# Attention mix: two stationary operands and output banks merged into one; order of the PE steps in some edge stages

A Trainium2 kernel in raw Bass, reviewed for correctness before it was run.

## The reference

~~~python
import numpy as np
import jax
import jax.numpy as jnp
def _softmax(x, axis=-1):
    return jax.nn.softmax(x, axis=axis)
def _gelu(x):
    return jax.nn.gelu(x, approximate=True)
def _silu(x):
    return jax.nn.silu(x)
def _sigmoid(x):
    return jax.nn.sigmoid(x)
def _layernorm(x, axis=-1, eps=1e-05):
    m = jnp.mean(x, axis=axis, keepdims=True)
    v = jnp.var(x, axis=axis, keepdims=True)
    return (x - m) / jnp.sqrt(v + eps)
def _scatter_add(tgt, idx, src, axis=0):
    return tgt.at[idx].add(src)
def _segment_sum(src, seg, n):
    return jax.ops.segment_sum(src, seg, n)
kernel_name = 'mk_gnn_preln_d4_gnn_r64_570b59'
def setup_inputs(seed: int=0):
    np.random.seed(seed)
    _w = jnp.asarray
    def _rec_inputs():
        import jax
        import jax.numpy as jnp
        _gk = jax.random.key(seed)
        x = -0.000202 + 1 * jax.random.normal(jax.random.fold_in(_gk, 1), (100000, 64), jnp.float32)
        src = jax.random.randint(jax.random.fold_in(_gk, 2), (25000,), 0, 100000, jnp.int32)
        dst = jax.random.randint(jax.random.fold_in(_gk, 3), (25000,), 0, 100000, jnp.int32)
        _o = jnp.argsort(dst, stable=True)
        src = src[_o]
        dst = dst[_o]
        edge_attr_32 = -9.77346e-05 + 0.999888 * jax.random.normal(jax.random.fold_in(_gk, 12), (25000, 32), jnp.float32)
        return (x, src, dst, edge_attr_32)
    x, src, dst, edge_attr_32 = _rec_inputs()
    def _L0_gnn_setup():
        import jax, jax.numpy as jnp
        import numpy as np
        N_NODES = 100000
        N_EDGES = 25000
        N_FEAT = 64
        E_FEAT = 32
        OUT_FEAT = 64
        def _xavier_normal(key, shape, gain):
            fan_out, fan_in = shape
            std = gain * np.sqrt(2.0 / (fan_in + fan_out))
            return jax.random.normal(key, shape, dtype=jnp.float32) * std
        key = jax.random.key(seed)
        ks = jax.random.split(key, 9)
        d_cat = 2 * N_FEAT + E_FEAT
        n_feat = jax.random.normal(ks[0], (N_NODES, N_FEAT), dtype=jnp.float32)
        e_feat = jax.random.normal(ks[1], (N_EDGES, E_FEAT), dtype=jnp.float32)
        src = jax.random.randint(ks[2], (N_EDGES,), 0, N_NODES, dtype=jnp.int32)
        dst = jax.random.randint(ks[3], (N_EDGES,), 0, N_NODES, dtype=jnp.int32)
        gain = np.sqrt(2.0)
        bound_msg = 1.0 / np.sqrt(d_cat)
        return {'n_feat': n_feat, 'e_feat': e_feat, 'src': src, 'dst': dst, 'W_msg_w': jax.random.uniform(ks[4], (OUT_FEAT, d_cat), jnp.float32, -bound_msg, bound_msg), 'W_msg_b': jax.random.uniform(ks[5], (OUT_FEAT,), jnp.float32, -bound_msg, bound_msg), 'W_w': _xavier_normal(ks[6], (2 * OUT_FEAT, d_cat), gain), 'W_b': jax.random.uniform(ks[7], (2 * OUT_FEAT,), jnp.float32, -bound_msg, bound_msg), 'a': _xavier_normal(ks[8], (2 * OUT_FEAT, 1), gain)}
    _L0_gnn_all = _L0_gnn_setup()
    _L0_gnn_in = {k: v for k, v in _L0_gnn_all.items() if k in ('W_msg_w', 'W_msg_b', 'W_w', 'W_b', 'a')}
    del _L0_gnn_all
    def _L1_gnn_setup():
        import jax, jax.numpy as jnp
        import numpy as np
        N_NODES = 100000
        N_EDGES = 25000
        D = 64
        key = jax.random.key(seed)
        k1, k2, k3, k4 = jax.random.split(key, 4)
        feat = jax.random.normal(k1, (N_NODES, D), dtype=jnp.float32)
        src = jax.random.randint(k2, (N_EDGES,), 0, N_NODES, dtype=jnp.int32)
        dst = jax.random.randint(k3, (N_EDGES,), 0, N_NODES, dtype=jnp.int32)
        bound = 1.0 / np.sqrt(D)
        fc_w = jax.random.uniform(k4, (D, D), dtype=jnp.float32, minval=-bound, maxval=bound)
        fc_b = jnp.zeros((D,), dtype=jnp.float32)
        return {'feat': feat, 'src': src, 'dst': dst, 'fc_w': fc_w, 'fc_b': fc_b}
    _L1_gnn_all = _L1_gnn_setup()
    _L1_gnn_in = {k: v for k, v in _L1_gnn_all.items() if k in ('fc_w', 'fc_b')}
    del _L1_gnn_all
    def _L2_gnn_setup():
        import jax, jax.numpy as jnp
        import numpy as np
        N_NODES = 50000
        N_EDGES = 12500
        D = 64
        def gcn_conv(x, W, b, src, dst, norm, num_nodes):
            h = x @ W
            msg = h[src] * norm[:, None]
            out = jax.ops.segment_sum(msg, dst, num_segments=num_nodes)
            return out + b
        key = jax.random.key(seed)
        k1, k2, k3, k4 = jax.random.split(key, 4)
        x = jax.random.normal(k1, (N_NODES, D), dtype=jnp.float32)
        edge_index = jax.random.randint(k2, (2, N_EDGES), 0, N_NODES, dtype=jnp.int64)
        W1 = jax.random.normal(k3, (D, D), dtype=jnp.float32) / np.sqrt(D)
        b1 = jnp.zeros((D,), dtype=jnp.float32)
        W2 = jax.random.normal(k4, (D, D), dtype=jnp.float32) / np.sqrt(D)
        b2 = jnp.zeros((D,), dtype=jnp.float32)
        return {'x': x, 'edge_index': edge_index, 'W1': W1, 'b1': b1, 'W2': W2, 'b2': b2}
    _L2_gnn_all = _L2_gnn_setup()
    _L2_gnn_in = {k: v for k, v in _L2_gnn_all.items() if k in ('W1', 'b1', 'W2', 'b2')}
    del _L2_gnn_all
    def _L3_gnn_setup():
        import jax, jax.numpy as jnp
        import numpy as np
        N_NODES = 100000
        def gcn_conv(x, src, dst, W, b):
            n = x.shape[0]
            xw = x @ W
            deg = jax.ops.segment_sum(jnp.ones_like(dst, dtype=xw.dtype), dst, num_segments=n)
            dinv = jnp.where(deg > 0, jax.lax.rsqrt(deg), 0.0)
            norm = dinv[src] * dinv[dst]
            out = jax.ops.segment_sum(norm[:, None] * xw[src], dst, num_segments=n)
            return out + b
        key = jax.random.key(seed)
        k1, k2, k3, k4, k5, k6 = jax.random.split(key, 6)
        d = 64
        E = 25000
        x = jax.random.normal(k1, (N_NODES, d), dtype=jnp.float32)
        edge_index = jax.random.randint(k2, (2, E), 0, N_NODES, dtype=jnp.int64)
        s = 1.0 / np.sqrt(d)
        W1 = jax.random.normal(k3, (d, d), dtype=jnp.float32) * s
        b1 = jax.random.normal(k4, (d,), dtype=jnp.float32) * 0.01
        W2 = jax.random.normal(k5, (d, d), dtype=jnp.float32) * s
        b2 = jax.random.normal(k6, (d,), dtype=jnp.float32) * 0.01
        return {'x': x, 'edge_index': edge_index, 'W1': W1, 'b1': b1, 'W2': W2, 'b2': b2}
    _L3_gnn_all = _L3_gnn_setup()
    _L3_gnn_in = {k: v for k, v in _L3_gnn_all.items() if k in ('W1', 'b1', 'W2', 'b2')}
    del _L3_gnn_all
    return {'x': x, 'src': src, 'dst': dst, 'edge_attr_32': edge_attr_32, 'L0_gnn_W_msg_w': _L0_gnn_in['W_msg_w'], 'L0_gnn_W_msg_b': _L0_gnn_in['W_msg_b'], 'L0_gnn_W_w': _L0_gnn_in['W_w'], 'L0_gnn_W_b': _L0_gnn_in['W_b'], 'L0_gnn_a': _L0_gnn_in['a'], 'L1_gnn_fc_w': _L1_gnn_in['fc_w'], 'L1_gnn_fc_b': _L1_gnn_in['fc_b'], 'L2_gnn_W1': _L2_gnn_in['W1'], 'L2_gnn_b1': _L2_gnn_in['b1'], 'L2_gnn_W2': _L2_gnn_in['W2'], 'L2_gnn_b2': _L2_gnn_in['b2'], 'L3_gnn_W1': _L3_gnn_in['W1'], 'L3_gnn_b1': _L3_gnn_in['b1'], 'L3_gnn_W2': _L3_gnn_in['W2'], 'L3_gnn_b2': _L3_gnn_in['b2']}
def reference(x, src, dst, edge_attr_32, L0_gnn_W_msg_w, L0_gnn_W_msg_b, L0_gnn_W_w, L0_gnn_W_b, L0_gnn_a, L1_gnn_fc_w, L1_gnn_fc_b, L2_gnn_W1, L2_gnn_b1, L2_gnn_W2, L2_gnn_b2, L3_gnn_W1, L3_gnn_b1, L3_gnn_W2, L3_gnn_b2):
    import jax
    import jax.numpy as jnp
    def _L0_gnn_ref(n_feat, e_feat, src, dst, W_msg_w, W_msg_b, W_w, W_b, a):
        import jax, jax.numpy as jnp
        import numpy as np
        N_NODES = 100000
        N_EDGES = 25000
        N_FEAT = 64
        E_FEAT = 32
        OUT_FEAT = 64
        def _xavier_normal(key, shape, gain):
            fan_out, fan_in = shape
            std = gain * np.sqrt(2.0 / (fan_in + fan_out))
            return jax.random.normal(key, shape, dtype=jnp.float32) * std
        feat_cat = jnp.concatenate([n_feat[src], n_feat[dst], e_feat], axis=1)
        w_feat = feat_cat @ W_w.T + W_b
        logits = jax.nn.leaky_relu(w_feat @ a[:, 0])
        seg_max = jax.ops.segment_max(logits, dst, num_segments=N_NODES)
        ex = jnp.exp(logits - seg_max[dst])
        seg_sum = jax.ops.segment_sum(ex, dst, num_segments=N_NODES)
        att = ex / seg_sum[dst]
        msg = feat_cat @ W_msg_w.T + W_msg_b
        agg = jax.ops.segment_sum(att[:, None] * msg, dst, num_segments=N_NODES)
        return jax.nn.relu(agg)
    def _L1_gnn_ref(feat, src, dst, fc_w, fc_b):
        import jax, jax.numpy as jnp
        import numpy as np
        N_NODES = 100000
        N_EDGES = 25000
        D = 64
        ones = jnp.ones((src.shape[0],), dtype=jnp.float32)
        out_deg = jnp.clip(jax.ops.segment_sum(ones, src, num_segments=N_NODES), 1.0)
        in_deg = jnp.clip(jax.ops.segment_sum(ones, dst, num_segments=N_NODES), 1.0)
        h = feat @ fc_w.T + fc_b
        h = h * (out_deg ** (-0.5))[:, None]
        agg = jax.ops.segment_sum(h[src], dst, num_segments=N_NODES)
        rst = agg * (in_deg ** (-0.5))[:, None]
        rst = rst + feat
        return rst
    def _L2_gnn_ref(x, edge_index, W1, b1, W2, b2):
        import jax, jax.numpy as jnp
        import numpy as np
        N_NODES = 50000
        N_EDGES = 12500
        D = 64
        def gcn_conv(x, W, b, src, dst, norm, num_nodes):
            h = x @ W
            msg = h[src] * norm[:, None]
            out = jax.ops.segment_sum(msg, dst, num_segments=num_nodes)
            return out + b
        num_nodes = x.shape[0]
        loops = jnp.arange(num_nodes, dtype=edge_index.dtype)
        src = jnp.concatenate([edge_index[0], loops])
        dst = jnp.concatenate([edge_index[1], loops])
        deg = jax.ops.segment_sum(jnp.ones_like(dst, dtype=x.dtype), dst, num_segments=num_nodes)
        dis = jnp.where(deg > 0, jax.lax.rsqrt(jnp.maximum(deg, 1.0)), 0.0)
        norm = dis[src] * dis[dst]
        out = gcn_conv(x, W1, b1, src, dst, norm, num_nodes)
        out = jax.nn.relu(out)
        out = jnp.where(out >= 0, out, 0.1 * out)
        out = gcn_conv(out, W2, b2, src, dst, norm, num_nodes)
        out = out + x
        return out
    def _L3_gnn_ref(x, edge_index, W1, b1, W2, b2):
        import jax, jax.numpy as jnp
        import numpy as np
        N_NODES = 100000
        def gcn_conv(x, src, dst, W, b):
            n = x.shape[0]
            xw = x @ W
            deg = jax.ops.segment_sum(jnp.ones_like(dst, dtype=xw.dtype), dst, num_segments=n)
            dinv = jnp.where(deg > 0, jax.lax.rsqrt(deg), 0.0)
            norm = dinv[src] * dinv[dst]
            out = jax.ops.segment_sum(norm[:, None] * xw[src], dst, num_segments=n)
            return out + b
        n = x.shape[0]
        loops = jnp.arange(n, dtype=edge_index.dtype)
        src = jnp.concatenate([edge_index[0], loops])
        dst = jnp.concatenate([edge_index[1], loops])
        out = jax.nn.relu(gcn_conv(x, src, dst, W1, b1))
        out = gcn_conv(out, src, dst, W2, b2)
        return jax.nn.relu(out + x)
    edge_index = jnp.stack([src, dst])
    h = jnp.maximum(_layernorm(x, axis=-1), 0.0)
    x = x + _L0_gnn_ref(h, edge_attr_32, src, dst, L0_gnn_W_msg_w, L0_gnn_W_msg_b, L0_gnn_W_w, L0_gnn_W_b, L0_gnn_a)
    h = jnp.maximum(_layernorm(x, axis=-1), 0.0)
    x = x + _L1_gnn_ref(h, src, dst, L1_gnn_fc_w, L1_gnn_fc_b)
    h = jnp.maximum(_layernorm(x, axis=-1), 0.0)
    x = x + _L2_gnn_ref(h, edge_index, L2_gnn_W1, L2_gnn_b1, L2_gnn_W2, L2_gnn_b2)
    h = jnp.maximum(_layernorm(x, axis=-1), 0.0)
    x = x + _L3_gnn_ref(h, edge_index, L3_gnn_W1, L3_gnn_b1, L3_gnn_W2, L3_gnn_b2)
    return x
_drawn_inputs = setup_inputs
def setup_inputs(seed=0):
    import zlib
    import numpy as np
    out = dict(_drawn_inputs(seed))
    spreads = {'L1_gnn_fc_b': (0.0, 0.348), 'L2_gnn_b1': (0.0, 0.32), 'L2_gnn_b2': (0.0, 0.1)}
    factors = {'L0_gnn_W_msg_b': 3.227,
     'L0_gnn_W_w': 39.896,
     'L0_gnn_W_b': 200.0,
     'L0_gnn_a': 3.972,
     'L3_gnn_b1': 23.899,
     'L3_gnn_b2': 21.596}
    for name, (base, spread) in spreads.items():
        noise = np.random.default_rng([zlib.crc32(name.encode()), seed]).standard_normal(out[name].shape)
        drawn = base * np.exp(spread * noise) if base else spread * noise
        out[name] = jnp.asarray(drawn.astype(out[name].dtype))
    for name, factor in factors.items():
        out[name] = (out[name] * factor).astype(out[name].dtype)
    return out
~~~

## The kernel before

This version passed the check below.

Parts that the change does not touch are left out, as marked.

~~~python
from contextlib import ExitStack
import concourse.bass as bass
from concourse import mybir
from concourse.alu_op_type import AluOpType as ALU
F32 = mybir.dt.float32
F16 = mybir.dt.float16
I32 = mybir.dt.int32
ACT = mybir.ActivationFunctionType
P = 128
N = 100000
E = 25000
F = 64
EF = 32
TILES = -(-E // P)
EPAD = TILES * P
GT = 4
GROUPS = TILES // GT
W = GT * P
UR = 2 * W
NODE_UNITS = -(-N // UR)
EDGE_UNITS = -(-EPAD // UR)
HALF = TILES // 2
LO = 512
HI = TILES
EPS = 1e-5
FAR = 1e30
ZERO_ROW = EPAD
UNROLL = 4
class Step:
# ... lines 30 to 35 left out
    def ring(self, r):
        return self.off % r
    def turn(self, r):
        return self.h * (UNROLL // r) + self.off // r
def need(eng, sem, value, cap=None):
# ... lines 41 to 51 left out
def pipeline(eng, n, parts):
    most = max(lag for lag, _ in parts)
    def slot(h, off, check):
        for lag, fn in parts:
            if not check or 0 <= off - lag < n:
                fn(Step(h, off - lag))
    head = -(-(most + UNROLL + 1) // UNROLL) * UNROLL
    tail = n // UNROLL * UNROLL
    for t in range(head):
        slot(0, t, True)
    with eng.Fori(head // UNROLL, tail // UNROLL) as h:
        for j in range(UNROLL):
            slot(h, j, False)
    for t in range(tail, n + most):
        slot(0, t, True)
def build(nc, A, out):
    with ExitStack() as top:
        def sb(name, shape, dt=F32, ctx=top):
            return ctx.enter_context(nc.sbuf_tensor(name, shape, dt))
        def dram(name, shape, dt=F32):
            return nc.dram_tensor(name, shape, dt).ap()
        bank = [top.enter_context(nc.psum_tensor(f"bank{i}", [P, 512], F32)) for i in range(8)]
        C = dict(
            ident=sb("ident", [P, P]), center=sb("center", [P, P]), mean=sb("mean", [P, P]),
            eps=sb("eps", [P, 1]), wconv=sb("wconv", [P, 4, P]), bias=sb("bias", [P, 8]),
            fc=sb("fc", [F + 1, F]), wm_se=sb("wm_se", [96, F]), wm_d=sb("wm_d", [F, F]),
            v_se=sb("v_se", [96, P]), v_d=sb("v_d", [F, P]), c0=sb("c0", [P, 1]),
            take_sum=sb("take_sum", [P, F]),
            src=sb("src_i", [P, TILES], I32), dst=sb("dst_i", [P, TILES], I32),
            scat=sb("scat_i", [P, TILES], I32), slot=sb("slot_i", [P, TILES], I32),
            slotf=sb("slot_f", [P, TILES]), oscale=sb("oscale", [P, TILES]))
        D = dict(
            xs=dram("xs_rows", (EPAD, F)), xd=dram("xd_rows", (EPAD, F)),
            table=dram("node_table", (HI * LO, 2)),
            same=dram("same_row", (1, EPAD)), f2=dram("f2_row", (1, EPAD)),
            osc=dram("osc_row", (1, EPAD)),
            row_sets=[dram(f"row_set{i}", (1, 3, EPAD)) for i in range(2)],
            src_pairs=[dram(f"src_pairs{i}", (TILES // 2, P, P)) for i in range(5)],
            dst_pairs=[dram(f"dst_pairs{i}", (TILES // 2, P, P)) for i in range(2)],
            rows=[dram(f"slot_rows{i}", (EPAD + 1, F)) for i in range(5)],
            res=[dram(f"res{i}", (F, EPAD)) for i in range(3)],
            own=[dram(f"self{i}", (F, EPAD)) for i in range(4)],
            h3=dram("h3_cols", (F, EPAD)))
        K = dict(nc=nc, A=A, out=out, bank=bank, C=C, D=D, sb=sb)
        with ExitStack() as ctx:
            hist = index_phase(K, ctx)
# ... lines 98 to 117 left out
def one(name, ctx, nc):
    sem = nc.alloc_semaphore(name)
# ... lines 120 to 133 left out
def index_phase(K, outer):
    nc, A, C, D, bank = K["nc"], K["A"], K["C"], K["D"], K["bank"]
    H = dict(
# ... lines 137 to 140 left out
    with Phase(nc) as ctx:
        def sb(name, shape, dt=F32):
            return ctx.enter_context(nc.sbuf_tensor(name, shape, dt))
# ... lines 144 to 165 left out
        mark = {}
        with nc.Block() as block:
            NW = 9 + 8 + 10
            @block.vector
            def _(v):
                n = [0]
                def link(ins):
                    n[0] += 1
                    ins.then_inc(s["v"], 1)
                    v.wait_ge(s["v"], n[0])
                v.memset(ed[:, 0:2, :], N)
                v.memset(ed[:, 2:4, :], -1)
                v.memset(C["wconv"][:, :, :], 0.0)
                v.memset(zrow[:, :], 0.0).then_inc(s["cleared"], 1)
                link(v.memset(C["eps"][:, :], EPS))
                link(v.memset(ones[:, :], 1.0))
                link(v.memset(C["center"][:, :], 0.0))
                link(v.memset(C["mean"][:, :], 0.0))
                link(v.memset(C["take_sum"][:, :], 0.0))
                for i in range(2):
                    link(v.memset(C["center"][i * F:i * F + F, i * F:i * F + F], -1.0 / F))
                    link(v.memset(C["mean"][i * F:i * F + F, i * F:i * F + F], 1.0 / F))
                link(v.memset(C["take_sum"][96:P, :], 1.0 / 32))
                v.wait_ge(s["pool"], 5)
                link(v.tensor_tensor(C["center"][:, :], C["center"][:, :], C["ident"][:, :], ALU.add))
                link(v.tensor_copy(H["io"][:, :], io[:, :]))
                link(v.tensor_copy(tnf[:, :], tn[:, :]))
                link(v.tensor_copy(pnf[:, :], pn[:, :]))
                v.wait_ge(s["weights"], NW * 16)
                link(v.tensor_scalar(a_rep[:, :], ones[:, 0:P], a_col[:, 0:1], None, ALU.mult))
                mark["a"] = n[0]
                v.wait_ge(s["loaded"], 9 * 16)
                link(v.tensor_copy(ef[:, :, :], ed[:, :, :]))
                same, last = q[:, 0, :], q[:, 1, :]
                link(v.tensor_tensor(same, ef[:, 1, :], ef[:, 2, :], ALU.is_equal))
                link(v.tensor_tensor(last, ef[:, 1, :], ef[:, 3, :], ALU.not_equal))
                link(v.tensor_scalar(q[:, 2, :], last, -2.0 * N, 2.0 * N, ALU.mult, ALU.add))
                link(v.tensor_tensor(q[:, 2, :], q[:, 2, :], ef[:, 1, :], ALU.add))
                mark["q"] = n[0]
                link(v.tensor_tensor_scan(q[:, 3, :], same, ones[0:HALF, :], 0.0, ALU.mult, ALU.add))
                link(v.tensor_tensor_scan(q[:, 4, :], same, ones[0:HALF, :], 1.0, ALU.mult, ALU.mult))
# ... lines 207 to 221 left out
                mark["f"] = n[0]
                v.wait_ge(s["pe"], 3)
                for i in range(3):
                    for j in range(2):
                        link(v.tensor_copy(tf[:, i, j::2], bank[2 + i][:, 128 * j:128 * j + HALF]))
                link(v.tensor_copy(tf[:, 3, 0::2], bank[5][:, 0:HALF]))
                link(v.tensor_copy(tf[:, 3, 1::2], bank[5][:, 128:128 + HALF]))
                for i, (hi, lo, clipped) in enumerate(((H["shi"], H["slo"], C["src"]), (H["dhi"], H["dlo"], C["dst"]))):
                    link(v.tensor_copy(hl[:, 0, :], tf[:, i, :]))
                    link(v.tensor_scalar(hl[:, 1, :], hl[:, 0, :], 9, None, ALU.logical_shift_right))
                    link(v.tensor_copy(hi[:, :], hl[:, 1, :]))
                    link(v.tensor_scalar(hl[:, 1, :], hl[:, 0, :], LO - 1, None, ALU.bitwise_and))
                    link(v.tensor_copy(lo[:, :], hl[:, 1, :]))
                    link(v.tensor_scalar(clipped[:, :], tf[:, i, :], float(N - 1), None, ALU.min))
                link(v.tensor_copy(C["scat"][:, :], tf[:, 2, :]))
                link(v.tensor_tensor(H["w1"][:, :], tf[:, 3, :], tnf[:, :], ALU.mult))
                link(v.tensor_scalar(H["w2"][:, :], tf[:, 3, :], pnf[:, 0:1], None, ALU.mult))
                v.wait_ge(s["pe"], 4)
                link(v.tensor_copy(C["wm_se"][:, :], bank[6][0:96, 0:F]))
                link(v.tensor_copy(C["wm_d"][:, :], bank[6][0:F, 64:128]))
                link(v.tensor_copy(C["fc"][0:F, :], bank[6][0:F, 128:192]))
                link(v.tensor_copy(C["v_se"][:, :], bank[6][0:96, 256:384]))
                link(v.tensor_copy(C["v_d"][:, :], bank[6][0:F, 384:512]))
                link(v.tensor_copy(C["c0"][:, :], bank[7][:, 0:1]))
            @block.gpsimd
            def _(g):
                g.memset(C["ident"][:, :], 0.0).then_inc(s["pool"], 1)
                g.wait_ge(s["pool"], 1)
                g.affine_select(out=C["ident"][:, :], in_=C["ident"][:, :], compare_op=ALU.not_equal, fill=1.0,
                                base=0, pattern=[[-1, P]], channel_multiplier=1).then_inc(s["pool"], 1)
                g.iota(io[:, :], pattern=[[1, LO]], base=0, channel_multiplier=0).then_inc(s["pool"], 1)
                g.iota(tn[:, :], pattern=[[P, TILES]], base=P, channel_multiplier=0).then_inc(s["pool"], 1)
                g.iota(pn[:, :], pattern=[[0, 1]], base=0, channel_multiplier=1).then_inc(s["pool"], 1)
            @block.sync
            def _(sp):
                def load(dst_ap, src_ap, sem=s["weights"]):
                    sp.dma_start(dst_ap, src_ap).then_inc(sem, 16)
# ... lines 259 to 284 left out
                load(fcw[:, :], A["L1_gnn_fc_w"])
                load(C["fc"][F:F + 1, :], A["L1_gnn_fc_b"].rearrange("(o f) -> o f", o=1), s["rows"])
                for i in range(5):
                    load(D["rows"][i][ZERO_ROW:ZERO_ROW + 1, :], zrow[:, :], s["rows"])
# ... lines 289 to 295 left out
            def _(pe):
                pe.wait_ge(s["v"], mark["scan"])
                pe.matmul(bank[0][0:1, 0:HALF], q[:, 4, 255:256], C["ident"][0:HALF, 0:HALF], start=True, stop=True)
                pe.matmul(bank[0][0:1, 128:128 + HALF], q[:, 3, 255:256], C["ident"][0:HALF, 0:HALF],
                          start=True, stop=True).then_inc(s["pe"], 1)
                pe.wait_ge(s["v"], mark["carry"])
                pe.matmul(bank[1][0:HALF, 0:1], carry[0:1, 0:HALF], ones[0:1, 0:1],
                          start=True, stop=True).then_inc(s["pe"], 1)
                for i, a in enumerate((ef[:, 0, :], ef[:, 1, :], q[:, 2, :], q[:, 1, :])):
                    for j in range(2):
# ... lines 306 to 312 left out
                pe.transpose(bank[6][0:F, 128:192], fcw[:, :], C["ident"][0:F, 0:F])
                pe.matmul(bank[6][0:96, 256:384], ww[:, 0:96], a_rep[:, :], start=True, stop=True)
                pe.matmul(bank[6][0:F, 384:512], ww[:, 96:160], a_rep[:, :], start=True, stop=True)
                pe.matmul(bank[7][:, 0:1], a_rep[:, :], wb[:, :], start=True, stop=True).then_inc(s["pe"], 1)
            @block.scalar
            def _(act):
# ... lines 319 to 323 left out
def table_phase(K, outer, H):
    nc, A, C, D, bank = K["nc"], K["A"], K["C"], K["D"], K["bank"]
    with Phase(nc) as ctx:
        def sb(name, shape, dt=F32):
            return ctx.enter_context(nc.sbuf_tensor(name, shape, dt))
        R = 4
# ... lines 330 to 341 left out
        with nc.Block() as block:
# ... lines 343 to 397 left out
            def _(sp):
                def keep(g):
                    k = g.ring(2)
                    sp.wait_ge(s["gathered"][k], g.turn(2) * (16 * GT) + 16 * GT)
                    sp.dma_start(tile_rows(D["xs"], g), ring[:, k, :].rearrange("p (t f) -> p t f", f=F)) \
                        .then_inc(s["kept"][k], 16)
# ... lines 404 to 410 left out
CENTER_LAG = {1: 1, 2: 2, 3: 4}
NORM_LAG = {1: 2, 2: 3, 3: 5}
CONV_LAG = {2: 4, 3: 6}
OUT_LAG = 7
def unit_phase(K, kind):
# ... lines 416 to 420 left out
    with Phase(nc) as ctx:
        def sb(name, r, shape=W, dt=F32):
            return ctx.enter_context(nc.sbuf_tensor(f"{kind}_{name}", [P, r, shape], dt))
# ... lines 424 to 443 left out
        def free_of_store(eng, buf, g):
            for i, item in enumerate(kept):
                if item[0] is buf:
                    need(eng, kept_sem[i][g.ring(2)], g.turn(2) * 16)
        def start(g, rows_in_all, per, total):
            u = g.at()
            return total - per if isinstance(u, int) and u == n - 1 else u * per
# ... lines 451 to 454 left out
        with nc.Block() as block:
            @block.sync
            def _(sp):
# ... lines 458 to 479 left out
                def store_fetched(g):
                    sp.wait_ge(s["gathered"][g.ring(2)], g.turn(2) * 32 + 32)
                    sp.dma_start(D["xd"][bass.ds(g.at() * 2 * P, 2 * P), :].rearrange("(t p) f -> p t f", p=P),
                                 fetch_ring[:, g.ring(2), :].rearrange("p (t f) -> p t f", f=F)) \
# ... lines 484 to 500 left out
            def _(pe):
                def turn(g):
                    pe.wait_ge(s["loaded"][g.ring(4)], g.turn(4) * 16 + 16)
                    need(pe, s["xT"], g.at(), n)
                    for j in range(GT):
# ... lines 506 to 508 left out
                def center(i, src, ready, r):
# ... lines 510 to 514 left out
                    return CENTER_LAG[i], part
                def variance(i):
                    def part(g):
                        pe.wait_ge(s["squared"][i], g.at(1))
# ... lines 519 to 523 left out
                def conv1(i):
                    def part(g):
# ... lines 526 to 528 left out
                        pe.matmul(bank[5][:, :], C["wconv"][:, 2 * i - 4, :], h[i][:, g.ring(2), :],
                                  start=True, stop=True).then_inc(s["conv1"][i], 1)
                    return CONV_LAG[i], part
                def conv2(i):
                    def part(g):
# ... lines 534 to 537 left out
                        pe.matmul(bank[6][:, :], C["wconv"][:, 2 * i - 3, :], act[i][:, g.ring(2), :],
                                  start=True, stop=True).then_inc(s["conv2"][i], 1)
                    return CONV_LAG[i], part
                def turn_back(g):
                    pe.wait_ge(s["x4"], g.at(1))
                    need(pe, s["out_rows"], g.at())
# ... lines 544 to 672 left out
def look_up(K, s, eng, ring, idx_ring):
    C = K["C"]
# ... lines 675 to 692 left out
def mask_phase(K):
    nc, C, D, bank = K["nc"], K["C"], K["D"], K["bank"]
    with Phase(nc) as ctx:
        loc = ctx.enter_context(nc.sbuf_tensor("loc", [P, 2, TILES], F32))
        turned = ctx.enter_context(nc.sbuf_tensor("mask_rows", [HALF, 3, 2, P], F32))
# ... lines 698 to 730 left out
def attention_phase(K):
    nc, A, C, D, bank = K["nc"], K["A"], K["C"], K["D"], K["bank"]
    n = GROUPS
    with Phase(nc) as ctx:
        def sb(name, p, r, w=W):
            return ctx.enter_context(nc.sbuf_tensor(f"at_{name}", [p, r, w], F32))
# ... lines 737 to 740 left out
        decay, weight = sb("decay", P, 2), sb("weight", P, 2)
        part, total = sb("part", P, 2), sb("total", P, 2)
        lnsum, inv, scaled, agg, relu = (sb(a, F, 2) for a in ("lnsum", "inv", "scaled", "agg", "relu"))
        x1, square, std, rstd, h1, res = (sb(a, F, 4 if a == "x1" else 2) for a in
                                            ("x1", "square", "std", "rstd", "h1", "res"))
        rows = sb("rows", P, 2, GT * F)
        s = sems(nc, ctx, "at", "filled loaded:4 loaded_x:4 edge_turned edge_copied seam logits z logit peak peak_in da db dd decay "
                 "weight part total mixed lnsum inv scaled agg relu x1 centered squared var std rstd h1 res "
                 "turned rows res_stored:2 rows_stored:2 pe_passed")
        with nc.Block() as block:
# ... lines 751 to 793 left out
            def loaded(g):
                return g.turn(4) * 64 + (80 if isinstance(g.at(), int) and g.at() == n - 1 else 64)
            @block.gpsimd
            def _(g):
                g.memset(edge_in[:, :, :], 1.0).then_inc(s["filled"], 1)
            @block.tensor
            def _(pe):
                def turn_edges(g):
                    k = g.ring(4)
                    pe.wait_ge(s["loaded"][k], loaded(g))
                    need(pe, s["edge_copied"], g.at())
                    pe.sem_inc(s["pe_passed"], 1)
                    for t in range(GT):
                        last = pe.matmul(bank[0][64:P, t * P:t * P + P], edge_in[:, k, t * 64:t * 64 + 64],
                                         C["ident"][:, :], start=True, stop=True)
                    last.then_inc(s["edge_turned"], 1)
                def logits(g):
                    k = g.ring(4)
                    pe.wait_ge(s["edge_copied"], g.at(1))
                    need(pe, s["z"], g.at())
                    pe.sem_inc(s["pe_passed"], 1)
                    pe.matmul(bank[1][:, :], C["v_se"][:, :], feat[0:96, k, :], start=True, stop=False)
                    pe.matmul(bank[1][:, :], C["v_d"][:, :], hd[:, k, :], start=False, stop=True).then_inc(s["logits"], 1)
                def mix(g):
                    k = g.ring(2)
                    pe.wait_ge(s["total"], g.at(1))
                    need(pe, s["agg"], g.at())
                    pe.sem_inc(s["pe_passed"], 1)
                    pe.matmul(bank[2][0:F, :], C["wm_se"][:, :], total[0:96, k, :], start=True, stop=True)
                    pe.matmul(bank[3][0:F, :], C["take_sum"][:, :], total[:, k, :], start=True, stop=True)
                    pe.matmul(bank[4][0:F, :], C["wm_d"][:, :], hd[:, g.ring(4), :], start=True, stop=True) \
                        .then_inc(s["mixed"], 1)
                def center(g):
                    pe.wait_ge(s["x1"], g.at(1))
                    need(pe, s["h1"], g.at())
                    pe.sem_inc(s["pe_passed"], 1)
                    pe.matmul(bank[5][0:F, :], C["center"][0:F, 0:F], x1[:, g.ring(4), :], start=True, stop=True) \
                        .then_inc(s["centered"], 1)
                def variance(g):
                    pe.wait_ge(s["squared"], g.at(1))
                    need(pe, s["std"], g.at())
                    pe.sem_inc(s["pe_passed"], 1)
                    pe.matmul(bank[6][0:F, :], C["mean"][0:F, 0:F], square[:, g.ring(2), :], start=True, stop=True) \
                        .then_inc(s["var"], 1)
                def turn(g):
                    pe.wait_ge(s["h1"], g.at(1))
                    need(pe, s["rows"], g.at())
                    pe.sem_inc(s["pe_passed"], 1)
# ... lines 842 to 844 left out
                    last.then_inc(s["turned"], 1)
                pipeline(pe, n, [(3, mix), (5, variance), (1, logits), (6, turn), (0, turn_edges), (4, center)])
            @block.scalar
            def _(act):
# ... lines 849 to 852 left out
                    need(act, s["logits"], g.at(-3), n)
                    act.activation(feat[F:P, g.ring(4), :], bank[0][F:P, :], ACT.Copy).then_inc(s["edge_copied"], 1)
                def bias_logits(g):
                    act.wait_ge(s["logits"], g.at(1))
                    need(act, s["logit"], g.at(-1), n)
                    act.activation(z[:, g.ring(2), :], bank[1][:, :], ACT.Identity, bias=C["c0"][:, 0:1]) \
                        .then_inc(s["z"], 1)
                def weights(g):
                    k = g.ring(2)
                    act.wait_ge(s["dd"], g.at(1))
                    need(act, s["total"], g.at(-1), n)
                    act.activation(decay[:, k, :], da[:, k, :], ACT.Exp).then_inc(s["decay"], 1)
                    act.wait_ge(s["db"], g.at(1))
                    need(act, s["part"], g.at(-1), n)
                    act.activation(weight[:, k, :], db[:, k, :], ACT.Exp).then_inc(s["weight"], 1)
                def invert_sum(g):
                    k = g.ring(2)
                    act.wait_ge(s["mixed"], g.at(1))
                    act.activation(lnsum[:, k, :], bank[3][0:F, :], ACT.Ln).then_inc(s["lnsum"], 1)
                    act.wait_ge(s["lnsum"], g.at(1))
                    need(act, s["scaled"], g.at(-1), n)
                    act.activation(inv[:, k, :], lnsum[:, k, :], ACT.Exp, scale=-1.0).then_inc(s["inv"], 1)
                def relu_agg(g):
                    k = g.ring(2)
                    act.wait_ge(s["agg"], g.at(1))
                    need(act, s["x1"], g.at(-1), n)
                    act.activation(relu[:, k, :], agg[:, k, :], ACT.Relu, bias=C["bias"][0:F, 4:5]).then_inc(s["relu"], 1)
                def squares(g):
                    act.wait_ge(s["centered"], g.at(1))
                    need(act, s["var"], g.at(-1), n)
                    act.activation(square[:, g.ring(2), :], bank[5][0:F, :], ACT.Square).then_inc(s["squared"], 1)
                def deviation(g):
                    k = g.ring(2)
                    act.wait_ge(s["var"], g.at(1))
                    act.activation(std[:, k, :], bank[6][0:F, :], ACT.Ln, bias=C["eps"][0:F, 0:1]).then_inc(s["std"], 1)
                    act.wait_ge(s["std"], g.at(1))
                    need(act, s["h1"], g.at(-1), n)
                    act.activation(rstd[:, k, :], std[:, k, :], ACT.Exp, scale=-0.5).then_inc(s["rstd"], 1)
                def copy_rows(g):
                    act.wait_ge(s["turned"], g.at(1))
                    need(act, s["rows_stored"][g.ring(2)], g.turn(2) * 16)
                    act.activation(rows[:, g.ring(2), :], bank[7][:, 0:GT * F], ACT.Copy).then_inc(s["rows"], 1)
                pipeline(act, n, [(3, invert_sum), (5, deviation), (1, bias_logits), (3, relu_agg), (6, copy_rows),
                                  (0, copy_edges), (4, squares), (1, weights)])
            @block.vector
            def _(v):
                def residual(g):
                    k = g.ring(2)
                    v.wait_ge(s["relu"], g.at(1))
                    v.wait_ge(s["loaded_x"][g.ring(4)], g.turn(4) * 16 + 16)
                    need(v, s["centered"], g.at(-3), n)
                    need(v, s["res"], g.at(-3), n)
                    v.tensor_tensor(x1[:, g.ring(4), :], xd[:, g.ring(4), :], relu[:, k, :], ALU.add).then_inc(s["x1"], 1)
                def sum_runs(g):
                    k = g.ring(2)
                    v.wait_ge(s["weight"], g.at(1))
                    need(v, s["total"], g.at(-1), n)
                    v.tensor_tensor(part[:, k, :], feat[:, g.ring(4), :], weight[:, k, :], ALU.mult) \
                        .then_inc(s["part"], 1)
                    v.wait_ge(s["part"], g.at(1))
                    v.wait_ge(s["decay"], g.at(1))
                    need(v, s["mixed"], g.at(-1), n)
                    need(v, s["total"], g.at())
                    first = isinstance(g.at(), int) and g.at() == 0
                    v.tensor_tensor_scan(total[:, k, :], decay[:, k, :], part[:, k, :],
                                         0.0 if first else total[:, 1 - k, W - 1:W], ALU.mult, ALU.add) \
                        .then_inc(s["total"], 1)
                def maxima(g):
                    k = g.ring(2)
# ... lines 922 to 954 left out
                def normalise(g):
# ... lines 956 to 961 left out
                    v.wait_ge(s["h1"], g.at(1))
                    need(v, s["res_stored"][k], g.turn(2) * 16)
                    v.tensor_tensor(res[:, k, :], x1[:, g.ring(4), :], h1[:, k, :], ALU.add).then_inc(s["res"], 1)
                def seams(g):
# ... lines 966 to 970 left out
def edge_phase(K, stage):
# ... lines 972 to 975 left out
    KR = F + 1 if first else F
    weight = C["fc"][:, :] if first else C["wconv"][0:F, i - 1, 0:F]
    bias = None if first else C["bias"][0:F, i - 1:i]
    with Phase(nc) as ctx:
        def sb(name, p, r, w=W, dt=F32):
            return ctx.enter_context(nc.sbuf_tensor(f"{stage}_{name}", [p, r, w], dt))
# ... lines 982 to 984 left out
        sets = ctx.enter_context(nc.sbuf_tensor(f"{stage}_sets", [KR, 4, 3, W], F32))
# ... lines 986 to 989 left out
        SCALE = 4 if norm else 3
        TURN_BACK = SCALE + 1 if not last else 3
# ... lines 992 to 996 left out
        NL = 2 + 1 + norm + 2 * last
# ... lines 998 to 1008 left out
        with nc.Block() as block:
            @block.sync
            def _(sp):
                def load(g):
# ... lines 1013 to 1026 left out
                    else:
                        get(before[:, k, :], cols(D["own"][i - 1], g))
                    if norm:
                        get(base[:, k, :], cols(D["res"][0 if first else 1], g))
                    if last:
# ... lines 1032 to 1046 left out
                def keep_rows(g):
                    k = g.ring(2)
                    sp.wait_ge(s["rows"], g.at(1))
                    sp.dma_start(tile_rows(D["rows"][i + 1], g), rows[:, k, :].rearrange("p (t f) -> p t f", f=F)) \
                        .then_inc(s["rows_stored"][k], 16)
                parts = [] if last else [(TURN_BACK + 2, keep_rows), (SCALE + 2, keep)]
                pipeline(sp, n, ([(4, keep_x)] if stage == "D" else []) + parts + [(0, load)]
                         + ([(2, load_late)] if norm else []))
                if stage == "D":
                    for k in range(4):
# ... lines 1057 to 1061 left out
            def loaded(g):
                return g.turn(4) * (16 * NL) + 16 * NL
            @block.gpsimd
            def _(gp):
# ... lines 1066 to 1075 left out
                def send(g):
                    k = g.ring(2)
                    pool_need(gp, s, s["sent"][k], g.turn(2) * (16 * GT))
                    gp.tensor_copy(sent_idx[:, k, :], C["scat"][:, bass.ds(g.at() * GT, GT)]).then_inc(s["sent_indexed"], 1)
                    pool_need(gp, s, s["sent_indexed"], g.at(1))
                    pool_need(gp, s, s["rows"], g.at(1))
                    for j in range(GT):
                        gp.indirect_dma_start(
                            out=K["out"], out_offset=bass.IndirectOffsetOnAxis(ap=sent_idx[:, k, j:j + 1], axis=0),
                            in_=rows[:, k, j * F:(j + 1) * F], in_offset=None,
                            bounds_check=N - 1, oob_is_err=False).then_inc(s["sent"][k], 16)
                pipeline(gp, n, [(0, fetch)] + ([(TURN_BACK + 1, send)] if last else []))
                if last:
                    for k in range(2):
                        gp.wait_ge(s["sent"][k], (n - k + 1) // 2 * 16 * GT)
            @block.tensor
            def _(pe):
                def turn(g):
                    k = g.ring(2)
                    if first:
                        pe.wait_ge(s["gs"], g.at(1))
                    else:
                        pe.wait_ge(s["gathered"][k], g.turn(2) * (16 * GT) + 16 * GT)
                    need(pe, s["part"], g.at(-1), n)
                    pe.sem_inc(s["pe_passed"], 1)
# ... lines 1101 to 1103 left out
                    fin.then_inc(s["turned"], 1)
                def product(g):
                    k = g.ring(2)
                    pe.wait_ge(s["total"] if first else s["full"], g.at(1))
                    need(pe, s["scaled"], g.at(-1), n)
                    pe.sem_inc(s["pe_passed"], 1)
                    pe.matmul(bank[2 + k][0:F, :], weight, (total if first else full)[:, k, :],
                              start=True, stop=True).then_inc(s["product"], 1)
                def center(g):
                    pe.wait_ge(s["x"], g.at(1))
                    need(pe, s["h"], g.at(-1), n)
                    pe.sem_inc(s["pe_passed"], 1)
                    pe.matmul(bank[4 + 3 * g.ring(2)][0:F, :], C["center"][0:F, 0:F], x[:, g.ring(4), :], start=True, stop=True) \
                        .then_inc(s["centered"], 1)
                def variance(g):
                    pe.wait_ge(s["squared"], g.at(1))
                    need(pe, s["std"], g.at())
                    pe.sem_inc(s["pe_passed"], 1)
                    pe.matmul(bank[5][0:F, :], C["mean"][0:F, 0:F], square[:, g.ring(2), :], start=True, stop=True) \
                        .then_inc(s["var"], 1)
                def turn_back(g):
                    pe.wait_ge(made_last, g.at(1))
                    need(pe, s["rows"], g.at())
                    pe.sem_inc(s["pe_passed"], 1)
                    for t in range(GT):
                        fin = pe.transpose(bank[6][:, t * F:t * F + F],
                                           hs_buf[:, g.ring(4 if last else 2), t * P:t * P + P], C["ident"][0:F, 0:F])
                    fin.then_inc(s["turned_back"], 1)
                parts = [(2, product), (1, turn)] + ([(4, variance)] if norm else []) + [(TURN_BACK, turn_back)]
                pipeline(pe, n, parts + ([(3, center)] if norm else []))
            @block.scalar
            def _(act):
                act.preload_act_table_set("natural_log_exp_and_others")
                def relu(g):
                    k = g.ring(2)
                    act.wait_ge(s["scaled"], g.at(1))
                    need(act, s["hs"], g.at(-1), n)
                    act.activation(h[:, k, :], scaled[:, k, :], ACT.Relu, bias=bias).then_inc(s["h"], 1)
                def squares(g):
                    act.wait_ge(s["centered"], g.at(1))
                    need(act, s["var"], g.at(-1), n)
                    act.activation(square[:, g.ring(2), :], bank[4 + 3 * g.ring(2)][0:F, :], ACT.Square).then_inc(s["squared"], 1)
                def deviation(g):
                    k = g.ring(2)
                    act.wait_ge(s["var"], g.at(1))
                    act.activation(std[:, k, :], bank[5][0:F, :], ACT.Ln, bias=C["eps"][0:F, 0:1]).then_inc(s["std"], 1)
                    act.wait_ge(s["std"], g.at(1))
                    need(act, s["h"], g.at(-1), n)
                    act.activation(rstd[:, k, :], std[:, k, :], ACT.Exp, scale=-0.5).then_inc(s["rstd"], 1)
                def copy_rows(g):
                    k = g.ring(2)
                    act.wait_ge(s["turned_back"], g.at(1))
                    if last:
                        need(act, s["sent"][k], g.turn(2) * (16 * GT))
                    else:
                        need(act, s["rows_stored"][k], g.turn(2) * 16)
                    act.activation(rows[:, k, :], bank[6][:, 0:GT * F], ACT.Copy).then_inc(s["rows"], 1)
                parts = ([(2, relu)] if mid else []) + ([(4, deviation)] if norm else [])
                pipeline(act, n, parts + [(TURN_BACK, copy_rows)] + ([(3, squares)] if norm else []))
            @block.vector
            def _(v):
                def finish(g):
                    k = g.ring(2)
                    v.wait_ge(s["product"], g.at(1))
                    need(v, s["h"] if mid else (s["y"] if last else s["x"]), g.at(-1), n)
                    v.tensor_tensor(scaled[:, k, :], bank[2 + k][0:F, :], factor[:, g.ring(4), :], ALU.mult) \
                        .then_inc(s["scaled"], 1)
                    if mid:
                        return
                    v.wait_ge(s["scaled"], g.at(1))
                    need(v, s["turned_back"] if last else s["centered"], g.at(-3), n)
                    if norm and first:
                        need(v, s["res"], g.at(-3), n)
                    if stage == "D":
                        need(v, s["kept_x"][g.ring(4)], g.turn(4) * 16)
                    if first:
                        v.tensor_tensor(x[:, g.ring(4), :], scaled[:, k, :], base[:, g.ring(4), :], ALU.add).then_inc(s["x"], 1)
                    elif norm:
                        v.scalar_tensor_tensor(x[:, g.ring(4), :], scaled[:, k, :], bias, base[:, g.ring(4), :],
                                               ALU.add, ALU.add).then_inc(s["x"], 1)
# ... lines 1184 to 1190 left out
                def sum_runs(g):
# ... lines 1192 to 1194 left out
                    need(v, s["given"], g.at(1))
                    need(v, s["total"], g.at(-3), n)
                    v.tensor_tensor(part[0:F, g.ring(4), :], bank[k][0:F, :], given[:, k, :], ALU.add) \
                        .then_inc(s["part"], 1)
                    v.wait_ge(s["part"], g.at(1))
                    need(v, s["product"] if first else s["full"], g.at(-1), n)
                    need(v, s["total"], g.at())
                    v.tensor_tensor_scan(total[:, k, :], same[:, g.ring(4), :], part[:, g.ring(4), :],
                                         0.0 if start else total[:, 1 - k, W - 1:W], ALU.mult, ALU.add) \
                        .then_inc(s["total"], 1)
                    if not first:
                        v.wait_ge(s["total"], g.at(1))
                        need(v, s["product"], g.at(-1), n)
                        v.tensor_tensor(full[:, k, :], total[:, k, :], before[:, g.ring(4), :], ALU.add) \
                            .then_inc(s["full"], 1)
                def normalise(g):
# ... lines 1211 to 1221 left out
                def scale(g):
# ... lines 1223 to 1225 left out
                    need(v, s["turned_back"], g.at(-1), n)
                    if norm:
                        v.wait_ge(s["loaded_late"][g.ring(4)], g.turn(4) * 16 + 16)
                    v.tensor_tensor(hs[:, k, :], h[:, k, :], (nfactor if norm else factor)[:, g.ring(4), :],
                                    ALU.mult).then_inc(s["hs"], 1)
                def give(g):
# ... lines 1232 to 1236 left out
                    if first:
                        v.wait_ge(s["gathered"][k], g.turn(2) * (16 * GT) + 16 * GT)
                        need(v, s["turned"], g.at(-1), n)
                        v.tensor_tensor(
# ... lines 1241 to 1246 left out
_INS = ["x", "src", "dst", "edge_attr_32", "L0_gnn_W_msg_w", "L0_gnn_W_msg_b", "L0_gnn_W_w", "L0_gnn_W_b",
        "L0_gnn_a", "L1_gnn_fc_w", "L1_gnn_fc_b", "L2_gnn_W1", "L2_gnn_b1", "L2_gnn_W2", "L2_gnn_b2",
        "L3_gnn_W1", "L3_gnn_b1", "L3_gnn_W2", "L3_gnn_b2"]
def kernel(**inputs):
# ... lines 1251 to 1256 left out
    for name in _INS:
        a = _np.ascontiguousarray(inputs[name])
        arrays[f"in_{name}_dram"] = a
        args[name] = nc.dram_tensor(f"in_{name}_dram", a.shape, _mybir.dt.from_np(a.dtype),
                                    kind="ExternalInput").ap()
    out = nc.dram_tensor("out_0_dram", (N, F), F32, kind="ExternalOutput").ap()
# ... lines 1263 to 1266 left out
~~~

## The change

The attention phase multiplied `total` by two stationary matrices, one for the message weights and one that sums the 32 rows of ones, into two PSUM banks. The change packs both into one 128x128 `wm_sum`, so one matmul gives the messages on partitions 0:64 and the softmax denominator on 64:128 of `bank[2]`, which saves a full fp32 pass per group. In the edge stages that are `mid` or `last`, the tensor engine now issues `turn` of the newer group before `product` of the older one, so the transpose no longer queues behind the wait for `full`.

~~~diff
--- before.py
+++ after.py
@@ -73,11 +73,11 @@
         bank = [top.enter_context(nc.psum_tensor(f"bank{i}", [P, 512], F32)) for i in range(8)]
         C = dict(
             ident=sb("ident", [P, P]), center=sb("center", [P, P]), mean=sb("mean", [P, P]),
             eps=sb("eps", [P, 1]), wconv=sb("wconv", [P, 4, P]), bias=sb("bias", [P, 8]),
-            fc=sb("fc", [F + 1, F]), wm_se=sb("wm_se", [96, F]), wm_d=sb("wm_d", [F, F]),
+            fc=sb("fc", [F + 1, F]), wm_d=sb("wm_d", [F, F]),
             v_se=sb("v_se", [96, P]), v_d=sb("v_d", [F, P]), c0=sb("c0", [P, 1]),
-            take_sum=sb("take_sum", [P, F]),
+            wm_sum=sb("wm_sum", [P, P]),
             src=sb("src_i", [P, TILES], I32), dst=sb("dst_i", [P, TILES], I32),
             scat=sb("scat_i", [P, TILES], I32), slot=sb("slot_i", [P, TILES], I32),
             slotf=sb("slot_f", [P, TILES]), oscale=sb("oscale", [P, TILES]))
         D = dict(
@@ -180,13 +180,13 @@
                 link(v.memset(C["eps"][:, :], EPS))
                 link(v.memset(ones[:, :], 1.0))
                 link(v.memset(C["center"][:, :], 0.0))
                 link(v.memset(C["mean"][:, :], 0.0))
-                link(v.memset(C["take_sum"][:, :], 0.0))
+                link(v.memset(C["wm_sum"][:, :], 0.0))
                 for i in range(2):
                     link(v.memset(C["center"][i * F:i * F + F, i * F:i * F + F], -1.0 / F))
                     link(v.memset(C["mean"][i * F:i * F + F, i * F:i * F + F], 1.0 / F))
-                link(v.memset(C["take_sum"][96:P, :], 1.0 / 32))
+                link(v.memset(C["wm_sum"][96:P, F:P], 1.0 / 32))
                 v.wait_ge(s["pool"], 5)
                 link(v.tensor_tensor(C["center"][:, :], C["center"][:, :], C["ident"][:, :], ALU.add))
                 link(v.tensor_copy(H["io"][:, :], io[:, :]))
                 link(v.tensor_copy(tnf[:, :], tn[:, :]))
@@ -236,9 +236,9 @@
                 link(v.tensor_copy(C["scat"][:, :], tf[:, 2, :]))
                 link(v.tensor_tensor(H["w1"][:, :], tf[:, 3, :], tnf[:, :], ALU.mult))
                 link(v.tensor_scalar(H["w2"][:, :], tf[:, 3, :], pnf[:, 0:1], None, ALU.mult))
                 v.wait_ge(s["pe"], 4)
-                link(v.tensor_copy(C["wm_se"][:, :], bank[6][0:96, 0:F]))
+                link(v.tensor_copy(C["wm_sum"][0:96, 0:F], bank[6][0:96, 0:F]))
                 link(v.tensor_copy(C["wm_d"][:, :], bank[6][0:F, 64:128]))
                 link(v.tensor_copy(C["fc"][0:F, :], bank[6][0:F, 128:192]))
                 link(v.tensor_copy(C["v_se"][:, :], bank[6][0:96, 256:384]))
                 link(v.tensor_copy(C["v_d"][:, :], bank[6][0:F, 384:512]))
@@ -818,10 +818,9 @@
                     k = g.ring(2)
                     pe.wait_ge(s["total"], g.at(1))
                     need(pe, s["agg"], g.at())
                     pe.sem_inc(s["pe_passed"], 1)
-                    pe.matmul(bank[2][0:F, :], C["wm_se"][:, :], total[0:96, k, :], start=True, stop=True)
-                    pe.matmul(bank[3][0:F, :], C["take_sum"][:, :], total[:, k, :], start=True, stop=True)
+                    pe.matmul(bank[2][:, :], C["wm_sum"][:, :], total[:, k, :], start=True, stop=True)
                     pe.matmul(bank[4][0:F, :], C["wm_d"][:, :], hd[:, g.ring(4), :], start=True, stop=True) \
                         .then_inc(s["mixed"], 1)
                 def center(g):
                     pe.wait_ge(s["x1"], g.at(1))
@@ -867,9 +866,9 @@
                     act.activation(weight[:, k, :], db[:, k, :], ACT.Exp).then_inc(s["weight"], 1)
                 def invert_sum(g):
                     k = g.ring(2)
                     act.wait_ge(s["mixed"], g.at(1))
-                    act.activation(lnsum[:, k, :], bank[3][0:F, :], ACT.Ln).then_inc(s["lnsum"], 1)
+                    act.activation(lnsum[:, k, :], bank[2][F:P, :], ACT.Ln).then_inc(s["lnsum"], 1)
                     act.wait_ge(s["lnsum"], g.at(1))
                     need(act, s["scaled"], g.at(-1), n)
                     act.activation(inv[:, k, :], lnsum[:, k, :], ACT.Exp, scale=-1.0).then_inc(s["inv"], 1)
                 def relu_agg(g):
@@ -1128,9 +1127,9 @@
                     for t in range(GT):
                         fin = pe.transpose(bank[6][:, t * F:t * F + F],
                                            hs_buf[:, g.ring(4 if last else 2), t * P:t * P + P], C["ident"][0:F, 0:F])
                     fin.then_inc(s["turned_back"], 1)
-                parts = [(2, product), (1, turn)] + ([(4, variance)] if norm else []) + [(TURN_BACK, turn_back)]
+                parts = ([(1, turn), (2, product)] if mid or last else [(2, product), (1, turn)]) + ([(4, variance)] if norm else []) + [(TURN_BACK, turn_back)]
                 pipeline(pe, n, parts + ([(3, center)] if norm else []))
             @block.scalar
             def _(act):
                 act.preload_act_table_set("natural_log_exp_and_others")
~~~

## The check

The check is the build for the chip, then a run in the instruction-level simulator with its race detector on. The run must end, and the outputs must be finite and agree with the reference within bounds. The ways it can end:

A. it passes
B. a data race: two accesses to the same memory (SBUF, PSUM or DRAM) that nothing orders, a PSUM bank conflict among them
C. a semaphore race: a wait that different increments can meet, or an increment or clear that is not ordered with a wait and can change what the wait sees
D. deadlock or hang: instructions wait on each other for ever, whether the build finds the cycle, the simulator stops, or the run times out
E. NaN or inf turns up in an output or on the way
F. wrong values: finite, but they differ from the reference by more than the check allows
G. a read of memory that was never written or still holds another tile's data, or an access out of bounds
H. the build refuses the kernel: no space, an operand or instruction that the hardware rules do not allow, or a check of the builder such as low-precision accumulation
I. the chip stops the program with an error

## The review, before the run

**Packed weights.** `wm_sum` is [128,128] and replaces two [.,64] tensors, so the bytes per partition are unchanged. The whole tile is set to 0.0. Then `[96:P, F:P]` gets 1/32 and `[0:96, 0:F]` gets the transposed weights from `bank[6]`. Rows 96:128 of columns 0:64 and rows 0:96 of columns 64:128 stay zero, so the blocks do not mix and nothing is read unwritten. Every write goes through `link`, and the number of `link` calls is unchanged, so the `mark` values hold. No visible use of `wm_se` or `take_sum` remains.

**Values.** Outputs 0:64 are the old product plus 0 times rows 96:128. Outputs 64:128 are 32 × (1/32) × denominator, as before. The old `take_sum` matmul already contracted all 128 rows of `total`, so the zero weights add no new 0·inf hazard. The output is 512 fp32 columns, exactly one bank, with `start=True`.

**bank[2], now with two readers.** PE writes it in `mix(g)`. ACT reads `[F:P]` for `lnsum` after `mixed`. The vector step that makes `scaled` is elided, but it must read `inv`, since `need(act, s["scaled"], g.at(-1), n)` guards that buffer. `inv(g)` comes after `act.wait_ge(s["lnsum"], g.at(1))`. The vector read of 0:F therefore follows the ACT read of F:P, and the two halves are different quadrants anyway.

The next `mix` waits on `need(pe, s["agg"], g.at())`. `agg` follows `scaled`, `inv` and `lnsum`, so both readers are finished. This is the chain that already protected `bank[3]`. `mixed` still rises once per group, on the last matmul.

**Partition shift.** `lnsum` starts at partition 0 while its input starts at 64, with 64 partitions. The start is quadrant-aligned and within 128. Input and output each carry their own start address. No rule seen requires them to match, but this is a new operand form for the Ln activation here.

**PE order in `mid`/`last`: deadlock.** Slot t now runs `turn(t-1)` and then `product(t-2)`.
- `turn(t-1)` needs `gathered(t-1)` and `part(t-3)`.
- `part(t-3)` needs `turned(t-3)`, issued in slot t-2.
- Vector work ahead of it cannot need `product(t-2)`, because that product needs `full(t-2)`, which the vector engine makes after `part(t-3)`.
- The `full` guard `need(v, s["product"], g.at(-1), n)` reaches only two groups back.
- In the last stage, Pool runs `send(t-6)` before `fetch(t-1)`. That needs `rows(t-6)`, whose `turn_back` is in PE slot t-3.

Every dependency points to an earlier slot. The head and tail slots use the same list, and `most` is unchanged.

**PE order: races.** The old order gave `turn(g)` an implied wait for `full(g-1)`, which is now gone. The explicit waits remain:
- `bank[k]` is guarded by `need(pe, s["part"], g.at(-1), n)`, which covers the reader two groups back. The vector engine may be reading `bank[1-k]`, a different bank.
- `bank[2+k]` is guarded by `scaled(g-2)`.
- `full[k]` is guarded by `product(g-2)`.
- `bank[6]` is guarded by `rows`.

Each of `turned` and `product` has one incrementing engine, in group order, so no wait can be met by a different increment. `gathered` wait values do not change. `pe_passed` gets the same total, and no visible line waits on it.

**Least trust.** The ACT read of `bank[2][F:P, :]` into partitions 0:64 deserves the least. Second is an elided buffer-release wait that might have leaned on the old PE order. The visible buffers do not.

Chances: A 0.88, B 0.04, C 0.01, D 0.03, E 0.005, F 0.015, G 0.005, H 0.01, I 0.005.

Forecast: A.

## The result

The version passed the check.

## Why

**Packed stationary matrix.** The tile is zeroed by `link(v.memset(C["wm_sum"][:, :], 0.0))` before either block is written. Then `C["wm_sum"][96:P, F:P]` gets 1/32 and `C["wm_sum"][0:96, 0:F]` gets the weights, so the two off blocks are written zeros.

`edge_in` is filled with ones by `g.memset(edge_in[:, :, :], 1.0)`. Rows 96:128 of `total` therefore appear to hold 32 equal copies of the denominator, and 32 × 1/32 restores it. Keeping the old column range, `[96:P, :]`, would have added the denominator to every message (not run). Dropping the zeroing would have made the matmul read unwritten memory (not run).

**Completion of the pair.** `mixed` rises on the `bank[4]` matmul, which stands after the `bank[2]` matmul in code. The Trainium skill's page "PSUM — Partial Sum Buffer" states that matmuls start and complete in program order, so one increment covers both. Putting it on the first matmul would have let readers of `bank[4]` start early (not run).

**bank[2] with two readers.**
- ACT reads `bank[2][F:P, :]` after `act.wait_ge(s["mixed"], g.at(1))`.
- It waits on `lnsum` before making `inv`.
- The vector step that makes `scaled` lies in elided lines. That it consumes `inv` is inferred from `need(act, s["scaled"], g.at(-1), n)`.
- On that reading its access to rows 0:64 comes after the ACT read. Rows 0:64 and 64:128 are different quadrants in any case.
- The next write waits on `need(pe, s["agg"], g.at())`, that is, on `agg` of the previous group. If `agg` is made from `scaled`, both readers are then done.

Had that release hung on a signal given before the `lnsum` read, the PE could have overwritten the denominators (not run).

**PE order in `mid`/`last` stages.** In slot t the PE now runs `turn(t-1)` and then `product(t-2)`. The old order gave `turn(g)` an unwritten wait: `product(g-1)` stood before it and waited for `full(g-1)`, which implies `part(g-1)`. That wait is gone.

What remains is `need(pe, s["part"], g.at(-1), n)`, which covers `part(g-2)`. This is enough if successive groups alternate between banks 0 and 1: `sum_runs` reads `bank[k]` and `turn` sets `k = g.ring(2)`, while the transposes' target and the `k` of `sum_runs` lie in elided lines. With a single bank, the written wait would have been one group short and only the old order would have hidden it (not run). `product` alternates between `bank[2 + k]` banks and keeps its `scaled` guard.

**No cycle.** `turn(t-1)` needs `part(t-3)`, which needs `turned(t-3)`, issued two slots earlier, in slot t-2. The new first step does not wait on the step now placed behind it. Had `turn` required `part(g-1)`, the order would still be live, since `part(t-2)` needs `turn(t-2)` from slot t-1; part of the early start would be lost (not run).

**What the evidence does not settle.** The pass shows that the elided guards hold in the simulated run. It does not show which elided line orders the gather buffers, `given` or `scaled`. No timing is shown, so whether either edit saves time is open.

## On a chip

No chip run is shown. The Trainium skill's page "PSUM — Partial Sum Buffer" says two engines on one bank and quadrant at the same time raise an error; the visible semaphores, with the elided `scaled` step inferred, keep `bank[2]` clear of that. The code now uses an Ln activation reading PSUM partitions 64:128 and writing SBUF partitions 0:64, and nothing shown measures that form, or the speed, on silicon.

## The review in hindsight

The forecast of a pass was right. The deciding step was naming the dependency that the reorder removed: "The old order gave `turn(g)` an implied wait for `full(g-1)`, which is now gone." It then went through the visible guards that remain, with the two-bank rotation of `bank[k]` in view, instead of stopping at the absence of a cycle.

One argument was too short. The review says the old `take_sum` matmul "already contracted all 128 rows of `total`, so the zero weights add no new 0·inf hazard." That covers output rows 64:128 only. Output rows 0:64 formerly contracted `total[0:96]`; they now also multiply rows 96:128 by zero. By the arithmetic alone, an infinite denominator would now give NaN in the messages (not run). The passing run shows no such value reached the output. The sounder argument is that those rows are sums of softmax weights taken after a maximum is subtracted, which depends on elided lines.

## What to carry to other kernels

When two steps on one in-order engine are swapped, write down every wait that the earlier step gave the later one for free, then check that the written waits cover each buffer at its real rotation depth. When two matmuls are merged by zero padding, check that the padding is written, and check which output rows now contract operand rows they did not touch before. When two PSUM banks become one, follow both readers to the signal that releases the bank to the next write.
